# Whole-table loads, a two-block lead and re-cut loop prologues in the node-block and edge passes

A Trainium2 kernel in raw Bass, reviewed for correctness before it was run.

## The reference

~~~python
import numpy as np
import jax
import jax.numpy as jnp
def _softmax(x, axis=-1):
    return jax.nn.softmax(x, axis=axis)
def _gelu(x):
    return jax.nn.gelu(x, approximate=True)
def _silu(x):
    return jax.nn.silu(x)
def _sigmoid(x):
    return jax.nn.sigmoid(x)
def _layernorm(x, axis=-1, eps=1e-05):
    m = jnp.mean(x, axis=axis, keepdims=True)
    v = jnp.var(x, axis=axis, keepdims=True)
    return (x - m) / jnp.sqrt(v + eps)
def _scatter_add(tgt, idx, src, axis=0):
    return tgt.at[idx].add(src)
def _segment_sum(src, seg, n):
    return jax.ops.segment_sum(src, seg, n)
kernel_name = 'mk_gnn_ffn_d1_gnn_r32_a14cb3'
def setup_inputs(seed: int=0):
    np.random.seed(seed)
    _w = jnp.asarray
    def _rec_inputs():
        import jax
        import jax.numpy as jnp
        _gk = jax.random.key(seed)
        x = -0.0003713 + 1 * jax.random.normal(jax.random.fold_in(_gk, 1), (3125, 256), jnp.float32)
        src = jax.random.randint(jax.random.fold_in(_gk, 2), (50000,), 0, 3125, jnp.int32)
        dst = jax.random.randint(jax.random.fold_in(_gk, 3), (50000,), 0, 3125, jnp.int32)
        _o = jnp.argsort(dst, stable=True)
        src = src[_o]
        dst = dst[_o]
        edge_attr_194 = 0.000189139 + 1.00015 * jax.random.normal(jax.random.fold_in(_gk, 11), (50000, 194), jnp.float32)
        return (x, src, dst, edge_attr_194)
    x, src, dst, edge_attr_194 = _rec_inputs()
    def _L0_gnn_setup():
        import jax, jax.numpy as jnp
        import numpy as np
        N = 50000
        E = 250000
        IN = 256
        OUT = 256
        H = 4
        C = OUT // H
        MSG = 128
        TIME = 64
        ED = MSG + TIME + 2
        def _glorot(k, shape):
            return (jax.random.normal(k, shape, jnp.float32) / np.sqrt(shape[0])).astype(jnp.float32)
        def _tconv(x, src, dst, edge_attr, Wq, bq, Wk, bk, Wv, bv, We, Ws, bs):
            n = x.shape[0]
            q = (x @ Wq + bq).reshape(n, H, C)
            k = (x @ Wk + bk).reshape(n, H, C)
            v = (x @ Wv + bv).reshape(n, H, C)
            e = (edge_attr @ We).reshape(-1, H, C)
            kj = k[src] + e
            vj = v[src] + e
            logits = jnp.einsum('ehc,ehc->eh', q[dst], kj) / np.sqrt(C)
            m = jax.lax.stop_gradient(jax.ops.segment_max(logits, dst, num_segments=n))
            ex = jnp.exp(logits - m[dst])
            denom = jax.ops.segment_sum(ex, dst, num_segments=n)
            a = ex / (denom[dst] + 1e-16)
            agg = jax.ops.segment_sum(vj * a[:, :, None], dst, num_segments=n)
            return agg.reshape(n, H * C) + x @ Ws + bs
        ks = jax.random.split(jax.random.key(seed), 16)
        z = lambda: jnp.zeros((H * C,), jnp.float32)
        inp = {'x': jax.random.normal(ks[0], (N, IN), jnp.float32), 'edge_index': jax.random.randint(ks[1], (2, E), 0, N), 'edge_attr': jax.random.normal(ks[2], (E, ED), jnp.float32), 'Wq1': _glorot(ks[3], (IN, H * C)), 'bq1': z(), 'Wk1': _glorot(ks[4], (IN, H * C)), 'bk1': z(), 'Wv1': _glorot(ks[5], (IN, H * C)), 'bv1': z(), 'We1': _glorot(ks[6], (ED, H * C)), 'Ws1': _glorot(ks[7], (IN, H * C)), 'bs1': z(), 'Wq2': _glorot(ks[8], (OUT, H * C)), 'bq2': z(), 'Wk2': _glorot(ks[9], (OUT, H * C)), 'bk2': z(), 'Wv2': _glorot(ks[10], (OUT, H * C)), 'bv2': z(), 'We2': _glorot(ks[11], (ED, H * C)), 'Ws2': _glorot(ks[12], (OUT, H * C)), 'bs2': z()}
        return inp
    _L0_gnn_all = _L0_gnn_setup()
    _L0_gnn_in = {k: v for k, v in _L0_gnn_all.items() if k in ('Wq1', 'bq1', 'Wk1', 'bk1', 'Wv1', 'bv1', 'We1', 'Ws1', 'bs1', 'Wq2', 'bq2', 'Wk2', 'bk2', 'Wv2', 'bv2', 'We2', 'Ws2', 'bs2')}
    del _L0_gnn_all
    def _L0_ffn_setup():
        import jax, jax.numpy as jnp
        import numpy as np
        B, S, D, E, H, K = (4, 128, 256, 8, 512, 2)
        key = jax.random.key(seed)
        ks = jax.random.split(key, 6)
        x = jax.random.normal(ks[0], (B, S, D), jnp.float32)
        Wg = jax.random.normal(ks[1], (D, E), jnp.float32) * 0.02
        bg = jnp.zeros((E,), jnp.float32)
        W1 = jax.random.normal(ks[2], (E, D, H), jnp.float32) * 0.02
        b1 = jnp.zeros((E, H), jnp.float32)
        W2 = jax.random.normal(ks[3], (E, H, D), jnp.float32) * 0.02
        b2 = jnp.zeros((E, D), jnp.float32)
        return {'x': x, 'Wg': Wg, 'bg': bg, 'W1': W1, 'b1': b1, 'W2': W2, 'b2': b2}
    _L0_ffn_all = _L0_ffn_setup()
    _L0_ffn_in = {k: v for k, v in _L0_ffn_all.items() if k in ('Wg', 'bg', 'W1', 'b1', 'W2', 'b2')}
    del _L0_ffn_all
    return {'x': x, 'src': src, 'dst': dst, 'edge_attr_194': edge_attr_194, 'L0_gnn_Wq1': _L0_gnn_in['Wq1'], 'L0_gnn_bq1': _L0_gnn_in['bq1'], 'L0_gnn_Wk1': _L0_gnn_in['Wk1'], 'L0_gnn_bk1': _L0_gnn_in['bk1'], 'L0_gnn_Wv1': _L0_gnn_in['Wv1'], 'L0_gnn_bv1': _L0_gnn_in['bv1'], 'L0_gnn_We1': _L0_gnn_in['We1'], 'L0_gnn_Ws1': _L0_gnn_in['Ws1'], 'L0_gnn_bs1': _L0_gnn_in['bs1'], 'L0_gnn_Wq2': _L0_gnn_in['Wq2'], 'L0_gnn_bq2': _L0_gnn_in['bq2'], 'L0_gnn_Wk2': _L0_gnn_in['Wk2'], 'L0_gnn_bk2': _L0_gnn_in['bk2'], 'L0_gnn_Wv2': _L0_gnn_in['Wv2'], 'L0_gnn_bv2': _L0_gnn_in['bv2'], 'L0_gnn_We2': _L0_gnn_in['We2'], 'L0_gnn_Ws2': _L0_gnn_in['Ws2'], 'L0_gnn_bs2': _L0_gnn_in['bs2'], 'L0_ffn_Wg': _L0_ffn_in['Wg'], 'L0_ffn_bg': _L0_ffn_in['bg'], 'L0_ffn_W1': _L0_ffn_in['W1'], 'L0_ffn_b1': _L0_ffn_in['b1'], 'L0_ffn_W2': _L0_ffn_in['W2'], 'L0_ffn_b2': _L0_ffn_in['b2']}
def reference(x, src, dst, edge_attr_194, L0_gnn_Wq1, L0_gnn_bq1, L0_gnn_Wk1, L0_gnn_bk1, L0_gnn_Wv1, L0_gnn_bv1, L0_gnn_We1, L0_gnn_Ws1, L0_gnn_bs1, L0_gnn_Wq2, L0_gnn_bq2, L0_gnn_Wk2, L0_gnn_bk2, L0_gnn_Wv2, L0_gnn_bv2, L0_gnn_We2, L0_gnn_Ws2, L0_gnn_bs2, L0_ffn_Wg, L0_ffn_bg, L0_ffn_W1, L0_ffn_b1, L0_ffn_W2, L0_ffn_b2):
    import jax
    import jax.numpy as jnp
    def _L0_gnn_ref(x, edge_index, edge_attr, Wq1, bq1, Wk1, bk1, Wv1, bv1, We1, Ws1, bs1, Wq2, bq2, Wk2, bk2, Wv2, bv2, We2, Ws2, bs2):
        import jax, jax.numpy as jnp
        import numpy as np
        N = 50000
        E = 250000
        IN = 256
        OUT = 256
        H = 4
        C = OUT // H
        MSG = 128
        TIME = 64
        ED = MSG + TIME + 2
        def _glorot(k, shape):
            return (jax.random.normal(k, shape, jnp.float32) / np.sqrt(shape[0])).astype(jnp.float32)
        def _tconv(x, src, dst, edge_attr, Wq, bq, Wk, bk, Wv, bv, We, Ws, bs):
            n = x.shape[0]
            q = (x @ Wq + bq).reshape(n, H, C)
            k = (x @ Wk + bk).reshape(n, H, C)
            v = (x @ Wv + bv).reshape(n, H, C)
            e = (edge_attr @ We).reshape(-1, H, C)
            kj = k[src] + e
            vj = v[src] + e
            logits = jnp.einsum('ehc,ehc->eh', q[dst], kj) / np.sqrt(C)
            m = jax.lax.stop_gradient(jax.ops.segment_max(logits, dst, num_segments=n))
            ex = jnp.exp(logits - m[dst])
            denom = jax.ops.segment_sum(ex, dst, num_segments=n)
            a = ex / (denom[dst] + 1e-16)
            agg = jax.ops.segment_sum(vj * a[:, :, None], dst, num_segments=n)
            return agg.reshape(n, H * C) + x @ Ws + bs
        src, dst = (edge_index[0], edge_index[1])
        h = jax.nn.relu(_tconv(x, src, dst, edge_attr, Wq1, bq1, Wk1, bk1, Wv1, bv1, We1, Ws1, bs1))
        return _tconv(h, src, dst, edge_attr, Wq2, bq2, Wk2, bk2, Wv2, bv2, We2, Ws2, bs2)
    def _L0_ffn_ref(x, Wg, bg, W1, b1, W2, b2):
        import jax, jax.numpy as jnp
        import numpy as np
        B, S, D, E, H, K = (4, 128, 256, 8, 512, 2)
        Bv, Sv, Dv = x.shape
        gate_scores = x @ Wg + bg
        _, idx = jax.lax.top_k(gate_scores, K)
        mask = jax.nn.one_hot(idx, E, dtype=x.dtype).sum(axis=-2)
        xf = x.reshape(-1, Dv)
        mf = mask.reshape(-1, E)
        h = jax.nn.gelu(jnp.einsum('td,edh->teh', xf, W1) + b1[None], approximate=False)
        y = jnp.einsum('teh,ehd->ted', h, W2) + b2[None]
        out = jnp.einsum('ted,te->td', y, mf)
        return out.reshape(Bv, Sv, Dv)
    edge_index = jnp.stack([src, dst])
    x = x + _L0_gnn_ref(_layernorm(x, axis=-1), edge_index, edge_attr_194, L0_gnn_Wq1, L0_gnn_bq1, L0_gnn_Wk1, L0_gnn_bk1, L0_gnn_Wv1, L0_gnn_bv1, L0_gnn_We1, L0_gnn_Ws1, L0_gnn_bs1, L0_gnn_Wq2, L0_gnn_bq2, L0_gnn_Wk2, L0_gnn_bk2, L0_gnn_Wv2, L0_gnn_bv2, L0_gnn_We2, L0_gnn_Ws2, L0_gnn_bs2)
    x = x + _L0_ffn_ref(_layernorm(x, axis=-1)[None], L0_ffn_Wg, L0_ffn_bg, L0_ffn_W1, L0_ffn_b1, L0_ffn_W2, L0_ffn_b2)[0]
    return x
_drawn_inputs = setup_inputs
def setup_inputs(seed=0):
    import zlib
    import numpy as np
    out = dict(_drawn_inputs(seed))
    spreads = {'L0_gnn_bq1': (0.0, 0.1),
     'L0_gnn_bk1': (0.0, 0.8),
     'L0_gnn_bv1': (0.0, 0.1),
     'L0_gnn_bs1': (0.0, 0.1),
     'L0_gnn_bq2': (0.0, 0.1),
     'L0_gnn_bk2': (0.0, 0.8),
     'L0_gnn_bv2': (0.0, 0.1),
     'L0_gnn_bs2': (0.0, 0.1),
     'L0_ffn_bg': (0.0, 0.1),
     'L0_ffn_b1': (0.0, 0.339),
     'L0_ffn_b2': (0.0, 0.1)}
    factors = {}
    for name, (base, spread) in spreads.items():
        noise = np.random.default_rng([zlib.crc32(name.encode()), seed]).standard_normal(out[name].shape)
        drawn = base * np.exp(spread * noise) if base else spread * noise
        out[name] = jnp.asarray(drawn.astype(out[name].dtype))
    for name, factor in factors.items():
        out[name] = (out[name] * factor).astype(out[name].dtype)
    return out
~~~

## The kernel before

This version passed the check below.

Parts that the change does not touch are left out, as marked.

~~~python
from contextlib import ExitStack
import numpy as np
import concourse.bass as bass
from concourse import mybir
from concourse.alu_op_type import AluOpType as ALU
P = 128
N, D, H, C = 3125, 256, 4, 64
NB = -(-N // P)
NP = NB * P
E_REAL, ED = 50000, 194
G = 14
PAIRS = G // 2
T = 392
HALVES = T // G
EDGES = T * P
ED0, ED1 = P, ED - P
HW = C + 1
ROW = H * HW + H
MAXAT = H * HW
SLOT = 4 + 2 * D
KAT, VAT = 4, 4 + D
NULL = EDGES
CH, CR = 4, T // 4
XN, XD, XH = 8, 256, 512
HC = XH // P
GT = 5
GN = GT * P
LOW = -1e30
INV = 1.0 / 8.0
EPS = 1e-5
ACT = mybir.ActivationFunctionType
AX = mybir.AxisListType
# ... lines 33 to 37 left out
class Chain:
    def __init__(self, eng, sem, passed=None):
        self.eng, self.sem, self.passed, self.base, self.n = eng, sem, passed, 0, 0
    def after(self, ins, alone=False):
        ins.then_inc(self.sem, 1)
        self.n += 1
        if alone:
            wait_alone(self.eng, self.sem, self.base + self.n, self.passed)
        else:
            self.eng.wait_ge(self.sem, self.base + self.n)
def wait_alone(eng, sem, value, passed):
    eng.wait_ge(sem, value)
    eng.sem_inc(passed, 1)
def kernel_program(nc, a):
    with ExitStack() as ctx:
        dram = lambda name, shape: nc.dram_tensor(name, shape, F32, kind="Internal").ap()
        tables = {"kv": dram("kv_table", (NP, 2 * D)), "q": dram("q_table", (NP, D)),
                  "skip": dram("skip_table", (NP, D)), "part": dram("partials", (EDGES + 1 + T, ROW))}
        keep = lambda name, shape, dt=F32: ctx.enter_context(nc.sbuf_tensor(name, shape, dt))
# ... lines 57 to 80 left out
def setup(nc, a, tables, k):
    with ExitStack() as ctx:
        sb = lambda name, shape, dt=F32: ctx.enter_context(nc.sbuf_tensor("su_" + name, shape, dt))
        sem = lambda name: ctx.enter_context(nc.semaphore("su_" + name))
# ... lines 85 to 90 left out
        U = 8
# ... lines 92 to 100 left out
        ps = ctx.enter_context(nc.psum_tensor("su_ps", [P, 512], F32))
        ps2 = ctx.enter_context(nc.psum_tensor("su_ps2", [P, 512], F32))
        ps3 = ctx.enter_context(nc.psum_tensor("su_ps3", [P, 512], F32))
# ... lines 104 to 107 left out
        def _(sp):
            sp.dma_start(dcol[:], a["dst_cols"]).then_inc(s_in, 16)
            for h in range(H):
                sp.dma_start(drow[h * G:(h + 1) * G], a["dst"].rearrange("(u t e) -> t u e", t=G, e=P)
                             ).then_inc(s_in, 16)
            sp.dma_start(dlb[:], a["dst_last"][None, :].to_broadcast([CR, T])).then_inc(s_in, 16)
            sp.dma_start(dlc[:], a["dst_last_cols"]).then_inc(s_in, 16)
            sp.dma_start(dl4[:], a["dst_last"][None, :].to_broadcast([H, T])).then_inc(s_in, 16)
            sp.wait_ge(s_null, 2)
            sp.dma_start(tables["part"][NULL:NULL + 1], null[:]).then_inc(s_nulled, 16)
            sp.wait_ge(s_nulled, 16)
        @block.gpsimd
# ... lines 120 to 137 left out
        def _(v):
            c = Chain(v, s_v)
            nc.vector.memset(null[:, 0:MAXAT], 0.0).then_inc(s_null, 1)
            nc.vector.memset(null[:, MAXAT:ROW], LOW).then_inc(s_null, 1)
            c.after(nc.vector.memset(zero[:], 0.0))
            v.wait_ge(s_in, 16 * 8)
            c.after(nc.vector.tensor_copy(k["dst_col"][:], dcol[:]))
            c.after(nc.vector.tensor_single_scalar(lo_i[:], dcol[:], P - 1, ALU.bitwise_and))
            c.after(nc.vector.tensor_single_scalar(hi_i[:], dcol[:], 7, ALU.arith_shift_right))
            c.after(nc.vector.tensor_copy(lo[:], lo_i[:]))
            c.after(nc.vector.tensor_copy(hi[:], hi_i[:]))
            v.wait_ge(s_pool, 9)
            c.after(nc.vector.tensor_copy(iota_b[:], iota_p[:]))
            nc.vector.tensor_tensor(hot_hi[:], hi[:].unsqueeze(2).to_broadcast([P, T, NB]),
                                    iota_p[:, None, 0:NB].to_broadcast([P, T, NB]), ALU.is_equal
                                    ).then_inc(s_hot, 1)
            for i in range(U):
                nc.vector.tensor_scalar(hot_lo[:, i], iota_b[:], lo[:, i:i + 1], None, ALU.is_equal
                                        ).then_inc(s_hot, 1)
            with v.Fori(1, T // U) as it:
                for i in range(U):
                    v.wait_ge(s_mm, it * U + (i - U + 1))
                    nc.vector.tensor_scalar(hot_lo[:, i], iota_b[:], lo[:, ds(it * U + i, 1)], None, ALU.is_equal
                                            ).then_inc(s_hot, 1)
            c.after(nc.vector.memset(k["new_fwd"][:], 0.0))
            c.after(nc.vector.memset(k["new_bwd"][:], 0.0))
            c.after(nc.vector.tensor_tensor(k["new_fwd"][:, :, 1:P], drow[:, :, 1:P], drow[:, :, 0:P - 1],
                                            ALU.not_equal))
            c.after(nc.vector.tensor_scalar(k["new_fwd"][:], k["new_fwd"][:], LOW, None, ALU.mult))
            c.after(nc.vector.tensor_copy(k["new_bwd"][:, :, 1:P], k["new_fwd"][:, :, P - 1:0:-1]))
            dl_b = dlb[:, None, :].to_broadcast([CR, CH, T])
            dl_c = dlc[:].unsqueeze(2).to_broadcast([CR, CH, T])
            same = hot_hi[0:CR].rearrange("p t n -> p (t n)")[:, 0:CH * T].rearrange("p (c t) -> p c t", c=CH)
# ... lines 171 to 174 left out
            c.after(nc.vector.tensor_tensor(k["chain_new"][:, 1:T], dl4[:, 1:T], dl4[:, 0:T - 1], ALU.not_equal))
            c.after(nc.vector.tensor_scalar(k["chain_new"][:], k["chain_new"][:], LOW, None, ALU.mult))
            nc.vector.tensor_copy(cnt[:], ps[:, 0:NB]).then_inc(s_cnt, 1)
            v.wait_ge(s_cum, 2)
            c.after(nc.vector.tensor_copy(tot[:], ps3[:, 0:NB]))
            c.after(nc.vector.tensor_tensor_scan(off[:], tot[:], zero[:], 0.0, ALU.add, ALU.add))
            c.after(nc.vector.tensor_tensor(off[:], off[:], tot[:], ALU.subtract))
            c.after(nc.vector.tensor_tensor(cum[:], ps2[:, 0:NB], off[:], ALU.add))
            v.wait_ge(s_cnt, 1)
            c.after(nc.vector.tensor_scalar(g1[:], cnt[:], 0.0, None, ALU.is_gt))
            c.after(nc.vector.tensor_scalar(t1[:], cum[:], -1.0, None, ALU.add))
            c.after(nc.vector.tensor_copy(ti[:], t1[:]))
            c.after(nc.vector.tensor_scalar(t1[:], t1[:], -float(NULL), None, ALU.add))
            c.after(nc.vector.tensor_tensor(t1[:], t1[:], g1[:], ALU.mult))
            c.after(nc.vector.tensor_scalar(t1[:], t1[:], float(NULL), None, ALU.add))
            c.after(nc.vector.tensor_copy(k["row_end"][:], t1[:]))
            c.after(nc.vector.tensor_scalar(t2[:], cum[:], -1.0, 0.0, ALU.add, ALU.max))
            c.after(nc.vector.tensor_copy(ti[:], t2[:]))
            c.after(nc.vector.tensor_single_scalar(ti[:], ti[:], 7, ALU.arith_shift_right))
# ... lines 194 to 198 left out
            c.after(nc.vector.tensor_tensor(t2[:], t2[:], tf[:], ALU.mult))
            c.after(nc.vector.tensor_scalar(t2[:], t2[:], float(NULL), None, ALU.add))
            c.after(nc.vector.tensor_copy(k["row_before"][:], t2[:]))
        @block.tensor
        def _(te):
            def count(n, i):
                te.wait_ge(s_hot, n + 2)
                hi_rows = hot_hi[:, n] if isinstance(n, int) else hot_hi[:, ds(n, 1)].rearrange("p t n -> p (t n)")
                nc.tensor.matmul(ps[:, 0:NB], hot_lo[:, i], hi_rows, start=first(n), stop=last(n)).then_inc(s_mm, 1)
            first = lambda n: isinstance(n, int) and n == 0
            last = lambda n: isinstance(n, int) and n == T - 1
            for i in range(U):
                count(i, i)
            with te.Fori(1, T // U - 1) as it:
                for i in range(U):
                    count(it * U + i, i)
            for i in range(U):
                count(T - U + i, i)
            te.wait_ge(s_cnt, 1)
            nc.tensor.matmul(ps2[:, 0:NB], tri[:], cnt[:], start=True, stop=True).then_inc(s_cum, 1)
            nc.tensor.matmul(ps3[:, 0:NB], ones[:], cnt[:], start=True, stop=True).then_inc(s_cum, 1)
def each(eng, step):
    step(0, 0, 1)
    with eng.Fori(0, (NB - 1) // 2) as it:
        step(it * 2 + 1, 1, it + 1)
        step(it * 2 + 2, 0, it + 2)
def later(j):
    return not isinstance(j, int) or j >= 2
def block_of(ap, j):
    if isinstance(j, int):
        return ap[:, j]
    return ap[:, ds(j, 1)].rearrange("p o d -> p (o d)")
def rows_of(table, j):
    return table[ds(j * P, P)] if not isinstance(j, int) else table[j * P:(j + 1) * P]
def node_blocks(nc, a, tables, k, kind):
    gather, proj, norm = kind != "first", kind != "last", kind != "middle"
    layer = 1 if kind == "first" else 2
    with ExitStack() as ctx:
        sb = lambda name, shape, dt=F32: ctx.enter_context(nc.sbuf_tensor(kind + "_" + name, shape, dt))
        sem = lambda name: ctx.enter_context(nc.semaphore(kind + "_" + name))
        ps_turn = ctx.enter_context(nc.psum_tensor(kind + "_turn", [P, 2, 512], F32))
        ps_out = ctx.enter_context(nc.psum_tensor(kind + "_out", [P, 2, 2, 512], F32))
        z, zT = sb("z", [P, 2, D]), sb("zT", [P, 2, 2, P])
        s_w, s_vec, s_z, s_turn, s_zT, s_mm, s_out = (
            sem(n) for n in ("weights", "vec", "z", "turned", "zT", "products", "outs"))
        s_in = [sem(f"in{i}") for i in range(2)]
        s_passed, s_ppassed = sem("passed"), sem("ppassed")
        if gather:
            skip, part = sb("skip", [P, 2, D]), sb("part", [P, 2, 2, ROW])
            idx = sb("idx", [P, 2, 2], U32)
            mx, dm, sc = sb("mx", [P, H]), sb("dm", [P, 2, H]), sb("sc", [P, 2, H])
            scaled, den = sb("scaled", [P, 2, H, HW]), sb("den", [P, H])
            joined = sb("joined", [P, D])
            s_idx, s_dm, s_sc = sem("idx"), sem("dm"), sem("sc")
            s_part = [sem(f"part{i}") for i in range(2)]
        if norm:
            xin = sb("x", [P, 2, D])
            stats, mv, rs, std = sb("stats", [P, 6]), sb("mv", [P, 2]), sb("rs", [P, 1]), sb("std", [P, 1])
            s_var, s_std = sem("var"), sem("std")
        if proj:
            w, bias = sb("w", [P, 2, 4 * D]), sb("bias", [P, 4 * D])
            outs = sb("outs", [P, 2, 4 * D])
            s_st = [sem(f"stored{i}") for i in range(2)]
        else:
            wg, bg, b2 = sb("wg", [P, 2, XN]), sb("bg", [P, XN]), sb("b2", [XN, D])
            sco, top = sb("sco", [P, XN]), sb("top", [P, 8])
            at_i, at_f, iota = sb("at_i", [P, 8], U32), sb("at_f", [P, 8]), sb("iota", [P, XN])
            hit, gT = sb("hit", [P, 2, XN]), sb("gT", [XN, P])
            s_iota, s_gate, s_hit, s_hitT, s_gT, s_mb, s_x1 = (
                sem(n) for n in ("iota", "gvec", "hit", "hitT", "gT", "maskb2", "x1"))
        loads = 16 * (int(norm) + int(gather))
        block = ctx.enter_context(nc.Block())
        @block.sync
        def _(sp):
            if proj:
                sp.dma_start(w[:], a[f"w{layer}"].rearrange("(c p) n -> p c n", p=P)).then_inc(s_w, 16)
                sp.dma_start(bias[:], a[f"bias{layer}"][None, :].to_broadcast([P, 4 * D])).then_inc(s_w, 16)
            else:
                sp.dma_start(wg[:], a["wg"].rearrange("(c p) n -> p c n", p=P)).then_inc(s_w, 16)
                sp.dma_start(bg[:], a["bg"][None, :].to_broadcast([P, XN])).then_inc(s_w, 16)
                sp.dma_start(b2[:], a["b2"]).then_inc(s_w, 16)
            def load(j, s):
                if norm:
                    sp.dma_start(xin[:, s], rows_of(a["x"], j)).then_inc(s_in[s], 16)
                if gather:
                    sp.dma_start(skip[:, s], rows_of(tables["skip"], j)).then_inc(s_in[s], 16)
            def store(j, s):
                sp.wait_ge(s_out, j + 1)
                for t, c0, c1 in (("kv", 0, 2 * D), ("q", 2 * D, 3 * D), ("skip", 3 * D, 4 * D)):
                    sp.dma_start(rows_of(tables[t], j), outs[:, s, c0:c1]).then_inc(s_st[s], 16)
            load(0, 0)
            load(1, 1)
            if proj:
                store(0, 0)
            with sp.Fori(0, (NB - 1) // 2 - 1) as it:
                sp.wait_ge(s_z, it * 2 + 1)
                load(it * 2 + 2, 0)
                if proj:
                    store(it * 2 + 1, 1)
                sp.wait_ge(s_z, it * 2 + 2)
                load(it * 2 + 3, 1)
                if proj:
                    store(it * 2 + 2, 0)
            sp.wait_ge(s_z, NB - 2)
            load(NB - 1, 0)
            if proj:
                store(NB - 2, 1)
                store(NB - 1, 0)
                sp.wait_ge(s_st[0], 48 * (NB // 2 + 1))
                sp.wait_ge(s_st[1], 48 * (NB // 2))
        @block.gpsimd
        def _(pool):
            if kind == "last":
                nc.gpsimd.iota(iota[:], pattern=[[1, XN]], base=0, channel_multiplier=0,
                               allow_small_or_imprecise_dtypes=True).then_inc(s_iota, 1)
            if gather:
                def step(j, s, use):
                    if later(j):
                        pool.wait_ge(s_z, j - 1)
                    col = slice(j, j + 1) if isinstance(j, int) else ds(j, 1)
                    nc.gpsimd.tensor_copy(idx[:, s, 0:1], k["row_end"][:, col]).then_inc(s_idx, 1)
                    nc.gpsimd.tensor_copy(idx[:, s, 1:2], k["row_before"][:, col]).then_inc(s_idx, 1)
                    wait_alone(pool, s_idx, j * 2 + 2, s_ppassed)
                    for r in range(2):
                        nc.gpsimd.indirect_dma_start(
                            part[:, s, r], None, tables["part"],
                            bass.IndirectOffsetOnAxis(idx[:, s, r:r + 1], 0)).then_inc(s_part[s], 16)
                each(pool, step)
        FRONT = {"first": 3, "middle": 6, "last": 11}[kind]
        BACK = 6
        @block.vector
        def _(v):
            c = Chain(v, s_vec, s_passed)
            def front(j, s, use):
                c.base, c.n = j * FRONT, 0
                v.wait_ge(s_in[s], use * loads)
                if later(j):
                    v.wait_ge(s_turn, j - 1)
                src = xin[:, s] if norm else None
                if gather:
                    v.wait_ge(s_part[s], use * 32)
                    c.after(nc.vector.tensor_tensor(mx[:], part[:, s, 0, MAXAT:ROW], part[:, s, 1, MAXAT:ROW],
                                                    ALU.max))
                    nc.vector.tensor_tensor(dm[:], part[:, s, :, MAXAT:ROW],
                                            mx[:, None, :].to_broadcast([P, 2, H]), ALU.subtract
                                            ).then_inc(s_dm, 1)
                    v.wait_ge(s_sc, j + 1)
                    c.after(nc.vector.tensor_tensor(
                        scaled[:], part[:, s, :, 0:MAXAT].rearrange("p r (h c) -> p r h c", h=H),
                        sc[:].unsqueeze(3).to_broadcast([P, 2, H, HW]), ALU.mult))
                    c.after(nc.vector.tensor_tensor(scaled[:, 0], scaled[:, 0], scaled[:, 1], ALU.add))
                    c.after(nc.vector.tensor_scalar(den[:], scaled[:, 0, :, C], 1e-16, None, ALU.add))
                    c.after(nc.vector.reciprocal(den[:], den[:]))
                    c.after(nc.vector.tensor_tensor(
                        joined[:].rearrange("p (h c) -> p h c", h=H), scaled[:, 0, :, 0:C],
                        den[:].unsqueeze(2).to_broadcast([P, H, C]), ALU.mult))
                    if kind == "middle":
                        nc.vector.tensor_tensor(z[:, s], joined[:], skip[:, s], ALU.add).then_inc(s_z, 1)
                    else:
                        c.after(nc.vector.tensor_tensor(joined[:], joined[:], skip[:, s], ALU.add))
                        src = block_of(k["x1"], j)
                        c.after(nc.vector.tensor_tensor(src, joined[:], xin[:, s], ALU.add), alone=True)
                if kind == "first":
                    wait_alone(v, s_in[s], use * loads, s_passed)
                if norm:
                    c.after(nc.vector.bn_stats(stats[:], src), alone=True)
                    c.after(nc.vector.bn_aggr(mv[:], stats[:]))
                    nc.vector.tensor_scalar(rs[:], mv[:, 1:2], EPS, None, ALU.add).then_inc(s_var, 1)
                    v.wait_ge(s_std, j + 1)
                    c.after(nc.vector.reciprocal(rs[:], std[:]))
                    nc.vector.tensor_scalar(z[:, s], src, mv[:, 0:1], rs[:, 0:1], ALU.subtract, ALU.mult
                                            ).then_inc(s_z, 1)
                assert c.n == FRONT, c.n
            def back_proj(j, s, use):
                v.wait_ge(s_mm, j + 1)
                if later(j):
                    v.wait_ge(s_st[s], (use - 1) * 48)
                nc.vector.tensor_tensor(outs[:, s], ps_out[:, s].rearrange("p b n -> p (b n)"), bias[:], ALU.add
                                        ).then_inc(s_out, 1)
            def back_gate(j, s, use):
                v.wait_ge(s_mm, j + 1)
                g.base, g.n = j * BACK, 0
                g.after(nc.vector.tensor_tensor(sco[:], ps_out[:, s, 0, 0:XN], bg[:], ALU.add), alone=True)
                g.after(nc.vector.max(top[:], sco[:]), alone=True)
                g.after(nc.vector.max_index(at_i[:], top[:], sco[:]))
                g.after(nc.vector.tensor_copy(at_f[:], at_i[:]))
                g.after(nc.vector.tensor_scalar(hit[:, 0], iota[:], at_f[:, 0:1], None, ALU.is_equal))
                g.after(nc.vector.tensor_scalar(hit[:, 1], iota[:], at_f[:, 1:2], None, ALU.is_equal))
                nc.vector.tensor_tensor(block_of(k["gate"], j), hit[:, 0], hit[:, 1], ALU.add)
                nc.vector.tensor_tensor(hit[:, 0], hit[:, 0], hit[:, 1], ALU.add).then_inc(s_hit, 1)
                v.wait_ge(s_hitT, j + 1)
                nc.vector.tensor_copy(gT[:], ps_out[0:XN, s, 0, P:2 * P]).then_inc(s_gT, 1)
                v.wait_ge(s_mb, j + 1)
                nc.vector.tensor_tensor(block_of(k["x1"], j), block_of(k["x1"], j), ps_out[:, s, 1, 0:D], ALU.add
                                        ).then_inc(s_x1, 1)
            v.wait_ge(s_w, 32 if proj else 48)
            if not proj:
                g = Chain(v, s_gate, s_passed)
                v.wait_ge(s_iota, 1)
            back = back_proj if proj else back_gate
            front(0, 0, 1)
            with v.Fori(0, (NB - 1) // 2) as it:
                front(it * 2 + 1, 1, it + 1)
                back(it * 2, 0, it + 1)
                front(it * 2 + 2, 0, it + 2)
                back(it * 2 + 1, 1, it + 1)
            back(NB - 1, 0, NB // 2 + 1)
        @block.scalar
        def _(act):
            def step(j, s, use):
                if gather:
                    act.wait_ge(s_dm, j + 1)
                    nc.scalar.activation(sc[:], dm[:], ACT.Exp, scale=INV).then_inc(s_sc, 1)
                if norm:
                    act.wait_ge(s_var, j + 1)
                    nc.scalar.activation(std[:], rs[:], ACT.Sqrt).then_inc(s_std, 1)
                act.wait_ge(s_turn, j + 1)
                turned = ps_turn[:, s, 0:D].rearrange("p (c n) -> p c n", c=2)
                if kind == "last":
                    nc.scalar.copy(k["xfT"][:, :, ds(j * P, P) if not isinstance(j, int) else slice(0, P)], turned)
                if later(j):
                    act.wait_ge(s_mm, j - 1)
                nc.scalar.activation(zT[:, s], turned, ACT.Relu if kind == "middle" else ACT.Copy
                                     ).then_inc(s_zT, 1)
            each(act, step)
        @block.tensor
        def _(te):
            def turn(j, s):
                te.wait_ge(s_z, j + 1)
                if later(j):
                    te.wait_ge(s_zT, j - 1)
                nc.tensor.transpose(ps_turn[:, s, 0:P], z[:, s, 0:P], k["ident"][:])
                nc.tensor.transpose(ps_turn[:, s, P:D], z[:, s, P:D], k["ident"][:]).then_inc(s_turn, 1)
            def products(j, s, look_back=True):
                te.wait_ge(s_zT, j + 1)
                if look_back:
                    te.wait_ge(s_out if proj else s_x1, j - 1)
                if proj:
                    for b in range(2):
                        for c in range(2):
                            mm = nc.tensor.matmul(ps_out[:, s, b], zT[:, s, c], w[:, c, b * 512:(b + 1) * 512],
                                                  start=(c == 0), stop=(c == 1))
                    mm.then_inc(s_mm, 1)
                else:
                    for c in range(2):
                        mm = nc.tensor.matmul(ps_out[:, s, 0, 0:XN], zT[:, s, c], wg[:, c],
                                              start=(c == 0), stop=(c == 1))
                    mm.then_inc(s_mm, 1)
                    te.wait_ge(s_hit, j + 1)
                    nc.tensor.transpose(ps_out[0:XN, s, 0, P:2 * P], hit[:, 0], k["ident"][:]).then_inc(s_hitT, 1)
                    te.wait_ge(s_gT, j + 1)
                    nc.tensor.matmul(ps_out[:, s, 1, 0:D], gT[:], b2[:], start=True, stop=True).then_inc(s_mb, 1)
            te.wait_ge(s_w, 32 if proj else 48)
            turn(0, 0)
            turn(1, 1)
            products(0, 0, look_back=False)
            with te.Fori(0, (NB - 1) // 2 - 1) as it:
                turn(it * 2 + 2, 0)
                products(it * 2 + 1, 1)
                turn(it * 2 + 3, 1)
                products(it * 2 + 2, 0)
            turn(NB - 1, 0)
            products(NB - 2, 1)
            products(NB - 1, 0)
def edge_pass(nc, a, tables, k, layer):
    with ExitStack() as ctx:
        nm = f"e{layer}_"
        sb = lambda name, shape, dt=F32: ctx.enter_context(nc.sbuf_tensor(nm + name, shape, dt))
        sem = lambda name: ctx.enter_context(nc.semaphore(nm + name))
        ps = lambda name, shape: ctx.enter_context(nc.psum_tensor(nm + name, shape, F32))
# ... lines 469 to 479 left out
        seg = sb("seg", [P, 2, 2, P])
        res = sb("res", [P, 2, G, ROW])
        s_w, s_zero, s_e, s_ee, s_prod, s_lg, s_lT, s_scan, s_mT, s_diff, s_w8, s_seg, s_wv, s_sum, s_res, s_max, s_mcol = (
            sem(n) for n in ("weights", "zeroed", "e", "eInSbuf", "prod", "logits", "turned", "scan", "maxT",
                             "diff", "expw", "seg", "weighted", "sums", "res", "maxBack", "maxcol"))
        s_ld = [sem(f"loaded{i}") for i in range(2)]
        s_tpassed, s_ppassed = sem("tpassed"), sem("ppassed")
        s_dr = [sem(f"drow{i}") for i in range(2)]
        s_g = [sem(f"gathered{i}") for i in range(2)]
        s_st = [sem(f"stored{i}") for i in range(2)]
        block = ctx.enter_context(nc.Block())
        LD = 64
        def stages(eng, stage):
            stage(0, 0, 0, True, False)
            stage(1, 1, 0, True, True)
            with eng.Fori(1, HALVES // 2 - 1) as i:
                stage(i * 2, 0, i, True, True)
                stage(i * 2 + 1, 1, i, True, True)
            last = HALVES // 2 - 1
            stage(HALVES - 2, 0, last, True, True)
            stage(HALVES - 1, 1, last, True, True)
            stage(HALVES, 0, last + 1, False, True)
        def stored(par, half2):
            return half2 - 1 if par == 0 else half2
        def pair_slot(par, p):
            return (PAIRS * par + p) % 2
        def pair_use(par, half2, p):
            return half2 * PAIRS + ((PAIRS * par + p) // 2 + 1)
        @block.sync
        def _(sp):
            w_dram = a[f"we{layer}"]
            sp.wait_ge(s_zero, 2)
            sp.dma_start(we[:, 0], w_dram[0:ED0]).then_inc(s_w, 16)
            sp.dma_start(we[0:ED1, 1], w_dram[ED0:ED]).then_inc(s_w, 16)
            def cols(ap, u, n):
                return ap[:, u * n:(u + 1) * n] if isinstance(u, int) else ap[:, ds(u * n, n)]
            def load(u, par):
                sp.dma_start(ft[:, par, 0], cols(a["ft"][0:ED0], u, G * P)).then_inc(s_ld[par], 16)
                sp.dma_start(ft[0:ED1, par, 1], cols(a["ft"][ED0:ED], u, G * P)).then_inc(s_ld[par], 16)
                sp.dma_start(si[:, par], cols(a["src_cols"], u, G)).then_inc(s_ld[par], 16)
                sp.dma_start(qi[:, par], cols(a["dst_cols"], u, G)).then_inc(s_ld[par], 16)
            def stage(u, par, half2, has_a, has_c):
                if isinstance(u, int) and u == 0:
                    load(0, 0)
                if has_c:
                    sp.wait_ge(s_lg, u * PAIRS)
                if has_a and not (isinstance(u, int) and u == HALVES - 1):
                    load(u + 1, 1 - par)
                if has_a:
                    if not (isinstance(u, int) and u < 2):
                        sp.wait_ge(s_seg, (u - 1) * PAIRS)
                    row = a["dst"][u * G * P:(u + 1) * G * P] if isinstance(u, int) else a["dst"][ds(u * G * P, G * P)]
                    sp.dma_start(drow[:, par], row[None, :].to_broadcast([P, G * P])).then_inc(s_dr[par], 16)
                if has_c:
                    sp.wait_ge(s_res, u * PAIRS)
                    sp.wait_ge(s_mcol, u)
                    lo = (u - 1) * (G * P)
                    rows = tables["part"][lo:lo + G * P] if isinstance(u, int) else tables["part"][ds(lo, G * P)]
                    sp.dma_start(rows.rearrange("(t p) w -> p t w", p=P), res[:, 1 - par]).then_inc(s_st[1 - par], 16)
            stages(sp, stage)
            for i in range(2):
                sp.wait_ge(s_st[i], 16 * (HALVES // 2))
        @block.gpsimd
        def _(pool):
            nc.gpsimd.memset(we[:], 0.0).then_inc(s_zero, 1)
            nc.gpsimd.memset(ft[:, :, 1], 0.0).then_inc(s_zero, 1)
            def stage(u, par, half2, has_a, has_c):
                if not has_a:
                    return
                wait_alone(pool, s_ld[par], half2 * LD + LD, s_ppassed)
                for p in range(PAIRS):
# ... lines 551 to 554 left out
                    for i in range(2):
                        nc.gpsimd.indirect_dma_start(
                            qg[:, slot, i], None, tables["q"],
                            bass.IndirectOffsetOnAxis(qi[:, par, 2 * p + i:2 * p + i + 1].bitcast(U32), 0)
                        ).then_inc(s_g[slot], 16)
                    wait_alone(pool, s_ee, pair + 1, s_ppassed)
                    for i in range(2):
                        nc.gpsimd.indirect_dma_start(
                            work[:, par, 2 * p + i, KAT:SLOT], None, tables["kv"],
                            bass.IndirectOffsetOnAxis(si[:, par, 2 * p + i:2 * p + i + 1].bitcast(U32), 0),
                            compute_op=ALU.add).then_inc(s_g[slot], 16)
            stages(pool, stage)
        @block.tensor
        def _(te):
# ... lines 569 to 579 left out
            def sums(u, par, p):
# ... lines 581 to 586 left out
                for i in range(2):
                    mm = nc.tensor.matmul(ps_s[:, slot, i, 0:MAXAT], seg[:, slot, i],
                                          work[:, 1 - par, 2 * p + i, 0:MAXAT], start=True, stop=True)
                mm.then_inc(s_sum, 1)
            def stage(u, par, half2, has_a, has_c):
                if has_a:
                    te.wait_ge(s_ld[par], half2 * LD + LD)
# ... lines 594 to 609 left out
        def _(act):
            def copy_e(u, par, p):
# ... lines 612 to 615 left out
                nc.scalar.copy(
                    work[:, par, 2 * p:2 * p + 2, KAT:SLOT].rearrange("p t (o d) -> p t o d", o=2),
                    ps_e[:, pair_slot(par, p), :, None, :].to_broadcast([P, 2, 2, D])).then_inc(s_ee, 1)
            def stage(u, par, half2, has_a, has_c):
                if has_a:
                    copy_e(u, par, 0)
# ... lines 622 to 638 left out
        def _(v):
# ... lines 640 to 670 left out
            def weigh(u, par, p):
# ... lines 672 to 681 left out
                nc.vector.tensor_tensor(
                    rows[:, :, :, 0:C], work[:, 1 - par, 2 * p:2 * p + 2, VAT:SLOT].rearrange(
                        "p t (h c) -> p t h c", h=H),
                    rows[:, :, :, C:HW].to_broadcast([P, 2, H, C]), ALU.mult).then_inc(s_wv, 1)
            def stage(u, par, half2, has_a, has_c):
                if has_c:
                    maxima(u, par, half2)
# ... lines 689 to 702 left out
def chain_pass(nc, a, tables, k, layer):
    with ExitStack() as ctx:
        nm = f"c{layer}_"
        sb = lambda name, shape, dt=F32: ctx.enter_context(nc.sbuf_tensor(nm + name, shape, dt))
        sem = lambda name: ctx.enter_context(nc.semaphore(nm + name))
        ps = lambda name, shape: ctx.enter_context(nc.psum_tensor(nm + name, shape, F32))
# ... lines 709 to 718 left out
        def _(sp):
            rows = tables["part"][0:EDGES].rearrange("(c r p) w -> p r c w", c=CH, p=P)
            sp.dma_start(last[:], rows[P - 1]).then_inc(s_in, 16)
            sp.wait_ge(s_out, CH)
            sp.wait_ge(s_m, 1)
# ... lines 724 to 727 left out
        def _(te):
            te.wait_ge(s_in, 16)
            for c in range(CH):
                tr = nc.tensor.transpose(ps_t[0:H, c * CR:(c + 1) * CR], last[:, c, MAXAT:ROW],
# ... lines 732 to 782 left out
def experts(nc, a, k):
    with ExitStack() as ctx:
        sb = lambda name, shape, dt=F32: ctx.enter_context(nc.sbuf_tensor("x_" + name, shape, dt))
        sem = lambda name: ctx.enter_context(nc.semaphore("x_" + name))
        ps = lambda name, shape: ctx.enter_context(nc.psum_tensor("x_" + name, shape, F32))
# ... lines 788 to 795 left out
        block = ctx.enter_context(nc.Block())
        def turns(eng, turn):
            for n in range(2):
                turn(n, n, 0, 0, n)
# ... lines 800 to 807 left out
        def _(sp):
            sp.dma_start(b1[:], a["b1_cols"]).then_inc(s_b1, 16)
            def turn(n, s, use, g, e):
                if not isinstance(n, int):
                    sp.wait_ge(s_y, n * GT - GT)
# ... lines 813 to 819 left out
            sp.dma_start(a["out"][0:full * P].rearrange("(b p) d -> p b d", p=P), k["x1"][:, 0:full]
                         ).then_inc(s_out, 16)
            sp.dma_start(a["out"][full * P:N], k["x1"][0:N - full * P, full]).then_inc(s_out, 16)
            sp.wait_ge(s_out, 32)
        @block.tensor
        def _(te):
            def turn(n, s, use, g, e):
                te.wait_ge(s_wt[s], use * 32 + 32)
                for hc in range(HC):
                    if not isinstance(n, int) or n * HC + hc >= 2:
# ... lines 830 to 847 left out
        def _(act):
            act.wait_ge(s_b1, 16)
            def turn(n, s, use, g, e):
                for hc in range(HC):
                    act.wait_ge(s_h, n * HC + hc + 1)
# ... lines 853 to 859 left out
        def _(v):
            def turn(n, s, use, g, e):
                for b in range(GT):
                    v.wait_ge(s_y, n * GT + b + 1)
# ... lines 864 to 869 left out
                    nc.vector.scalar_tensor_tensor(out=x1, in0=ps_y[:, (s * GT + b) % 2, 0:XD], scalar=m, in1=x1,
                                                   op0=ALU.mult, op1=ALU.add).then_inc(s_acc, 1)
            turns(v, turn)
def kernel(x, src, dst, edge_attr_194, **w):
# ... lines 874 to 896 left out
    aps = {n[3:]: nc.dram_tensor(n, v.shape, mybir.dt.from_np(v.dtype), kind="ExternalInput").ap()
           for n, v in arrays.items()}
    aps["out"] = nc.dram_tensor("out", (N, D), F32, kind="ExternalOutput").ap()
# ... lines 900 to 903 left out
~~~

## The change

The node-block passes stop loading x and skip one block at a time. They bring in the whole table with two DMAs per tensor, blocks 0 to 2 first and the rest behind, and in the last pass x lands directly in the resident `x1` buffer. VectorE now runs its front half two blocks ahead of its back half, so the PE, ScalarE and store work of a block overlaps more. The first trips of the loops in `each`, `stages` and the PE program are unrolled with constant indices, and the loops start later.

~~~diff
--- before.py
+++ after.py
@@ -218,17 +218,21 @@
             nc.tensor.matmul(ps2[:, 0:NB], tri[:], cnt[:], start=True, stop=True).then_inc(s_cum, 1)
             nc.tensor.matmul(ps3[:, 0:NB], ones[:], cnt[:], start=True, stop=True).then_inc(s_cum, 1)
 def each(eng, step):
     step(0, 0, 1)
-    with eng.Fori(0, (NB - 1) // 2) as it:
+    step(1, 1, 1)
+    step(2, 0, 2)
+    with eng.Fori(1, (NB - 1) // 2) as it:
         step(it * 2 + 1, 1, it + 1)
         step(it * 2 + 2, 0, it + 2)
 def later(j):
     return not isinstance(j, int) or j >= 2
 def block_of(ap, j):
     if isinstance(j, int):
         return ap[:, j]
     return ap[:, ds(j, 1)].rearrange("p o d -> p (o d)")
+def blocks(table):
+    return table.rearrange("(b p) d -> p b d", p=P)
 def rows_of(table, j):
     return table[ds(j * P, P)] if not isinstance(j, int) else table[j * P:(j + 1) * P]
 def node_blocks(nc, a, tables, k, kind):
     gather, proj, norm = kind != "first", kind != "last", kind != "middle"
@@ -243,17 +247,17 @@
             sem(n) for n in ("weights", "vec", "z", "turned", "zT", "products", "outs"))
         s_in = [sem(f"in{i}") for i in range(2)]
         s_passed, s_ppassed = sem("passed"), sem("ppassed")
         if gather:
-            skip, part = sb("skip", [P, 2, D]), sb("part", [P, 2, 2, ROW])
+            skip, part = sb("skip", [P, NB, D]), sb("part", [P, 2, 2, ROW])
             idx = sb("idx", [P, 2, 2], U32)
             mx, dm, sc = sb("mx", [P, H]), sb("dm", [P, 2, H]), sb("sc", [P, 2, H])
             scaled, den = sb("scaled", [P, 2, H, HW]), sb("den", [P, H])
             joined = sb("joined", [P, D])
             s_idx, s_dm, s_sc = sem("idx"), sem("dm"), sem("sc")
             s_part = [sem(f"part{i}") for i in range(2)]
         if norm:
-            xin = sb("x", [P, 2, D])
+            xin = k["x1"] if kind == "last" else sb("x", [P, NB, D])
             stats, mv, rs, std = sb("stats", [P, 6]), sb("mv", [P, 2]), sb("rs", [P, 1]), sb("std", [P, 1])
             s_var, s_std = sem("var"), sem("std")
         if proj:
             w, bias = sb("w", [P, 2, 4 * D]), sb("bias", [P, 4 * D])
@@ -276,35 +280,19 @@
             else:
                 sp.dma_start(wg[:], a["wg"].rearrange("(c p) n -> p c n", p=P)).then_inc(s_w, 16)
                 sp.dma_start(bg[:], a["bg"][None, :].to_broadcast([P, XN])).then_inc(s_w, 16)
                 sp.dma_start(b2[:], a["b2"]).then_inc(s_w, 16)
-            def load(j, s):
+            for part_of, lo, hi in ((0, 0, 3), (1, 3, NB)):
                 if norm:
-                    sp.dma_start(xin[:, s], rows_of(a["x"], j)).then_inc(s_in[s], 16)
+                    sp.dma_start(xin[:, lo:hi], blocks(a["x"])[:, lo:hi]).then_inc(s_in[part_of], 16)
                 if gather:
-                    sp.dma_start(skip[:, s], rows_of(tables["skip"], j)).then_inc(s_in[s], 16)
+                    sp.dma_start(skip[:, lo:hi], blocks(tables["skip"])[:, lo:hi]).then_inc(s_in[part_of], 16)
             def store(j, s):
                 sp.wait_ge(s_out, j + 1)
                 for t, c0, c1 in (("kv", 0, 2 * D), ("q", 2 * D, 3 * D), ("skip", 3 * D, 4 * D)):
                     sp.dma_start(rows_of(tables[t], j), outs[:, s, c0:c1]).then_inc(s_st[s], 16)
-            load(0, 0)
-            load(1, 1)
             if proj:
-                store(0, 0)
-            with sp.Fori(0, (NB - 1) // 2 - 1) as it:
-                sp.wait_ge(s_z, it * 2 + 1)
-                load(it * 2 + 2, 0)
-                if proj:
-                    store(it * 2 + 1, 1)
-                sp.wait_ge(s_z, it * 2 + 2)
-                load(it * 2 + 3, 1)
-                if proj:
-                    store(it * 2 + 2, 0)
-            sp.wait_ge(s_z, NB - 2)
-            load(NB - 1, 0)
-            if proj:
-                store(NB - 2, 1)
-                store(NB - 1, 0)
+                each(sp, lambda j, s, use: store(j, s))
                 sp.wait_ge(s_st[0], 48 * (NB // 2 + 1))
                 sp.wait_ge(s_st[1], 48 * (NB // 2))
         @block.gpsimd
         def _(pool):
@@ -330,12 +318,13 @@
         def _(v):
             c = Chain(v, s_vec, s_passed)
             def front(j, s, use):
                 c.base, c.n = j * FRONT, 0
-                v.wait_ge(s_in[s], use * loads)
+                if isinstance(j, int) and j == 0:
+                    v.wait_ge(s_in[0], loads)
                 if later(j):
                     v.wait_ge(s_turn, j - 1)
-                src = xin[:, s] if norm else None
+                src = block_of(xin, j) if norm else None
                 if gather:
                     v.wait_ge(s_part[s], use * 32)
                     c.after(nc.vector.tensor_tensor(mx[:], part[:, s, 0, MAXAT:ROW], part[:, s, 1, MAXAT:ROW],
                                                     ALU.max))
@@ -352,15 +341,12 @@
                     c.after(nc.vector.tensor_tensor(
                         joined[:].rearrange("p (h c) -> p h c", h=H), scaled[:, 0, :, 0:C],
                         den[:].unsqueeze(2).to_broadcast([P, H, C]), ALU.mult))
                     if kind == "middle":
-                        nc.vector.tensor_tensor(z[:, s], joined[:], skip[:, s], ALU.add).then_inc(s_z, 1)
+                        nc.vector.tensor_tensor(z[:, s], joined[:], block_of(skip, j), ALU.add).then_inc(s_z, 1)
                     else:
-                        c.after(nc.vector.tensor_tensor(joined[:], joined[:], skip[:, s], ALU.add))
-                        src = block_of(k["x1"], j)
-                        c.after(nc.vector.tensor_tensor(src, joined[:], xin[:, s], ALU.add), alone=True)
-                if kind == "first":
-                    wait_alone(v, s_in[s], use * loads, s_passed)
+                        c.after(nc.vector.tensor_tensor(joined[:], joined[:], block_of(skip, j), ALU.add))
+                        c.after(nc.vector.tensor_tensor(src, joined[:], src, ALU.add), alone=True)
                 if norm:
                     c.after(nc.vector.bn_stats(stats[:], src), alone=True)
                     c.after(nc.vector.bn_aggr(mv[:], stats[:]))
                     nc.vector.tensor_scalar(rs[:], mv[:, 1:2], EPS, None, ALU.add).then_inc(s_var, 1)
@@ -396,13 +382,22 @@
                 g = Chain(v, s_gate, s_passed)
                 v.wait_ge(s_iota, 1)
             back = back_proj if proj else back_gate
             front(0, 0, 1)
-            with v.Fori(0, (NB - 1) // 2) as it:
+            front(1, 1, 1)
+            front(2, 0, 2)
+            back(0, 0, 1)
+            v.wait_ge(s_in[1], loads)
+            front(3, 1, 2)
+            back(1, 1, 1)
+            with v.Fori(2, (NB - 1) // 2) as it:
+                front(it * 2, 0, it + 1)
+                back(it * 2 - 2, 0, it)
                 front(it * 2 + 1, 1, it + 1)
-                back(it * 2, 0, it + 1)
-                front(it * 2 + 2, 0, it + 2)
-                back(it * 2 + 1, 1, it + 1)
+                back(it * 2 - 1, 1, it)
+            front(NB - 1, 0, NB // 2 + 1)
+            back(NB - 3, 0, NB // 2)
+            back(NB - 2, 1, NB // 2)
             back(NB - 1, 0, NB // 2 + 1)
         @block.scalar
         def _(act):
             def step(j, s, use):
@@ -428,11 +423,11 @@
                 if later(j):
                     te.wait_ge(s_zT, j - 1)
                 nc.tensor.transpose(ps_turn[:, s, 0:P], z[:, s, 0:P], k["ident"][:])
                 nc.tensor.transpose(ps_turn[:, s, P:D], z[:, s, P:D], k["ident"][:]).then_inc(s_turn, 1)
-            def products(j, s, look_back=True):
+            def products(j, s):
                 te.wait_ge(s_zT, j + 1)
-                if look_back:
+                if later(j):
                     te.wait_ge(s_out if proj else s_x1, j - 1)
                 if proj:
                     for b in range(2):
                         for c in range(2):
@@ -450,10 +445,14 @@
                     nc.tensor.matmul(ps_out[:, s, 1, 0:D], gT[:], b2[:], start=True, stop=True).then_inc(s_mb, 1)
             te.wait_ge(s_w, 32 if proj else 48)
             turn(0, 0)
             turn(1, 1)
-            products(0, 0, look_back=False)
-            with te.Fori(0, (NB - 1) // 2 - 1) as it:
+            products(0, 0)
+            turn(2, 0)
+            products(1, 1)
+            turn(3, 1)
+            products(2, 0)
+            with te.Fori(1, (NB - 1) // 2 - 1) as it:
                 turn(it * 2 + 2, 0)
                 products(it * 2 + 1, 1)
                 turn(it * 2 + 3, 1)
                 products(it * 2 + 2, 0)
@@ -491,15 +490,14 @@
         LD = 64
         def stages(eng, stage):
             stage(0, 0, 0, True, False)
             stage(1, 1, 0, True, True)
+            stage(2, 0, 1, True, True)
             with eng.Fori(1, HALVES // 2 - 1) as i:
-                stage(i * 2, 0, i, True, True)
                 stage(i * 2 + 1, 1, i, True, True)
-            last = HALVES // 2 - 1
-            stage(HALVES - 2, 0, last, True, True)
-            stage(HALVES - 1, 1, last, True, True)
-            stage(HALVES, 0, last + 1, False, True)
+                stage(i * 2 + 2, 0, i + 1, True, True)
+            stage(HALVES - 1, 1, HALVES // 2 - 1, True, True)
+            stage(HALVES, 0, HALVES // 2, False, True)
         def stored(par, half2):
             return half2 - 1 if par == 0 else half2
         def pair_slot(par, p):
             return (PAIRS * par + p) % 2
~~~

## The check

The check is the build for the chip, then a run in the instruction-level simulator with its race detector on. The run must end, and the outputs must be finite and agree with the reference within bounds. The ways it can end:

A. it passes
B. a data race: two accesses to the same memory (SBUF, PSUM or DRAM) that nothing orders, a PSUM bank conflict among them
C. a semaphore race: a wait that different increments can meet, or an increment or clear that is not ordered with a wait and can change what the wait sees
D. deadlock or hang: instructions wait on each other for ever, whether the build finds the cycle, the simulator stops, or the run times out
E. NaN or inf turns up in an output or on the way
F. wrong values: finite, but they differ from the reference by more than the check allows
G. a read of memory that was never written or still holds another tile's data, or an access out of bounds
H. the build refuses the kernel: no space, an operand or instruction that the hardware rules do not allow, or a check of the builder such as low-precision accumulation
I. the chip stops the program with an error

## The review, before the run

**Trip counts (NB = 25, HALVES = 28).**
- `each` runs 0, 1, 2, then `it` 1..11 gives 3..24. Safe.
- VectorE fronts are 0..3, 4..23, 24. Backs are 0, 1, 2..21, 22, 23, 24. Each `use` equals j//2+1. Safe.
- PE turns are 0..3, 4..23, 24. Products are 0..2, 3..22, 23, 24. Safe.
- `stages` runs 0, 1, 2, then 3..26, 27, 28, with half2 = u//2. Safe.

**Loads.** `s_in[0]` and `s_in[1]` each receive exactly `loads`. They are waited for once, before front 0 and before front 3. Safe.

**DRAM skip in "middle".** `store(j)` waits for `s_out >= j + 1`, which follows front(j) and therefore the load that covers block j. The load of blocks 3..24 is disjoint from stores 0..2. Safe.

**Buffer reuse.**
- `z`: front(j) waits for `s_turn >= j - 1`.
- `ps_turn`: turn(j) waits for `s_zT >= j - 1`.
- `ps_out`: products(j) waits for `s_out` or `s_x1 >= j - 1`.
- `outs`: back(2) waits for 48.
- All safe.

**Deadlock in "last".** products(0) holds the PE until back(0), which follows front(2). Front(2) needs ScalarE step 2, and so step 1, and so turn(1). Turn(1) is issued before products(0). The same holds for each later j. Safe.

**Space.** `skip` and `x` cost 25,600 bytes per partition each, which fits beside the visible buffers. `FRONT` counts of 3, 6 and 11 still hold.

**Doubtful 1: waits that land on `bn_stats`.** The old code had `if kind == "first": wait_alone(v, s_in[s], use * loads, s_passed)` immediately before `bn_stats`. It repeated a wait already made, so its only effect was to put a `sem_inc` between the wait and `bn_stats`.

The visible code does this consistently. The wait before `bn_stats`, `bn_aggr`, `max`, `max_index` and the indirect DMAs of the node pass goes through `wait_alone` or `alone=True`. Waits before `tensor_tensor`, `tensor_scalar` or `tensor_copy` do not. That pattern reads as a build limit on those instructions carrying a wait, most likely one whose value sits in a register.

The change deletes the separator. In "first", `v.wait_ge(s_in[0], loads)` now stands directly before `bn_stats` for j = 0. Inside the loop the register-valued `v.wait_ge(s_turn, j - 1)` does so for every j. "last" keeps its separator through `alone=True`. No page states such a limit, so this is inferred from the code. If it is real, the build stops before anything runs.

**Doubtful 2: `xfT` columns.** ScalarE's step is unchanged: `k["xfT"][:, :, ds(j * P, P) if not isinstance(j, int) else slice(0, P)]`. The `slice(0, P)` was right only while 0 was the sole constant j. `each` now calls `step(1, 1, 1)` and `step(2, 0, 2)` with Python ints.

In "last", blocks 0, 1 and 2 therefore all write columns 0..127, and columns 128..383 are never written. Block 0's tokens get block 2's activations. `experts` then multiplies unwritten, NaN-filled columns for tokens 128..383. No visible line clears `xfT`. This alone rules out a pass once the program runs.

The three overwrites are on one in-order engine.

The other helpers (`rows_of`, `block_of`, the pool's `col`) handle constant j in general.

**Least trust.** For the first failure, the `s_turn` wait directly before `bn_stats` in "first". For a certain failure later on, the `slice(0, P)` of `xfT`.

A 2%, B 8%, C 3%, D 3%, E 24%, F 3%, G 14%, H 42%, I 1%

Forecast: H.

## The result

The version read memory that it had not written, or went out of bounds.

~~~text
RuntimeError: Attempt to read data for sbuf tensor xfT (id: 100) accessed memory that's potentially conflicting with
  - e2_ft (line 465, 
~~~

## The repair

A later version passed the same check. Against the failing version:

~~~diff
--- before.py
+++ after.py
@@ -404,19 +404,19 @@
                 if gather:
                     act.wait_ge(s_dm, j + 1)
                     nc.scalar.activation(sc[:], dm[:], ACT.Exp, scale=INV).then_inc(s_sc, 1)
                 if norm:
                     act.wait_ge(s_var, j + 1)
                     nc.scalar.activation(std[:], rs[:], ACT.Sqrt).then_inc(s_std, 1)
                 act.wait_ge(s_turn, j + 1)
                 turned = ps_turn[:, s, 0:D].rearrange("p (c n) -> p c n", c=2)
                 if kind == "last":
-                    nc.scalar.copy(k["xfT"][:, :, ds(j * P, P) if not isinstance(j, int) else slice(0, P)], turned)
+                    nc.scalar.copy(k["xfT"][:, :, ds(j * P, P) if not isinstance(j, int) else slice(j * P, j * P + P)], turned)
                 if later(j):
                     act.wait_ge(s_mm, j - 1)
                 nc.scalar.activation(zT[:, s], turned, ACT.Relu if kind == "middle" else ACT.Copy
                                      ).then_inc(s_zT, 1)
             each(act, step)
         @block.tensor
         def _(te):
             def turn(j, s):
                 te.wait_ge(s_z, j + 1)
~~~

## Why

**The fault.** ScalarE's step in the last node pass writes the transposed, normalised block into `xfT` with this line:

`nc.scalar.copy(k["xfT"][:, :, ds(j * P, P) if not isinstance(j, int) else slice(0, P)], turned)`

For a symbolic `j` the destination is columns j*128 to j*128+127. For any Python int it is columns 0 to 127, whatever the int is. That was correct while `each` made one constant call, `step(0, 0, 1)`, and its loop began at trip 0.

The change left this line alone but altered `each`. It added `step(1, 1, 1)` and `step(2, 0, 2)` and started the loop at `it` = 1. With NB = 25 the writes become:

- j = 0, 1, 2 (ints): columns 0..127, three times.
- j = 3..24 (symbolic, `it` 1..11): columns 384..3199.
- Columns 128..383: no write at all.

**How the message comes about.** `edge_pass` names its tensors with `nm = f"e{layer}_"` and allocates them in its own `ExitStack`. `e2_ft` is therefore the feature buffer of the second edge pass, released when that pass ends. The message shows that `xfT` shares bytes with it. Bytes of `e2_ft` that neither `xfT` nor another tensor overwrote since still count as `e2_ft`'s.

A later read of `xfT` met such bytes, and the simulator refused it. The consumer is presumably the expert matmuls, since the first group of GN = 640 tokens would span the gap of 128..383. Those lines are left out, and the message as printed does not name the reading instruction or its columns.

There is a second harm that the run did not reach. Columns 0..127 would hold block 2's activations in place of block 0's, so tokens 0..127 would have had wrong values too (not run).

**The repair.** One expression changes: `slice(0, P)` becomes `slice(j * P, j * P + P)`. Constants 0, 1 and 2 now write columns 0..127, 128..255 and 256..383. With the loop's 384..3199 this covers all 3200 columns once. It cures the fault and does not merely silence the check: the gap closes, the overwriting of block 0 ends, and the check, which compares values, passed.

**What has nothing to do with it.** The repaired version keeps everything else in the change. That includes the whole-table loads, `x1` used as `xin`, the two-block lead on VectorE, the re-cut `stages` and the deleted `wait_alone(v, s_in[s], use * loads, s_passed)` before `bn_stats`. All of it passed, so none of it is a fault under this check.

**Not settled.** **The three copies.** The three copies into the same columns carry no increment of their own, but the `s_var` wait between the first two depends on the first copy: step 1's `Exp` comes after that copy on ScalarE and raises `s_sc`, for which VectorE waits before it raises `s_var`. Nothing printed shows that the race detector reported them.

## On a chip

By the code, yes: the writes of blocks 1 and 2 go to the wrong columns whatever the checker does, so the experts would take block 2's activations for tokens 0..127 and leftover bytes for tokens 128..383, and the output rows 0..383 would be wrong. This rests on the index arithmetic in the code and on `experts` reading `xfT` by token, in lines that are left out; no chip run is shown.

## The review in hindsight

The review named the cause exactly under "Doubtful 2", down to columns 128..383 and block 2's data standing in block 0's place, but chose another letter.

The first wrong step was ranking "Doubtful 1" above it. From the habit of using `wait_alone` before `bn_stats`, the review inferred a build limit, admitted that "No page states such a limit", and still gave H 42%. The repaired version keeps the bare `v.wait_ge(s_turn, j - 1)` in front of `bn_stats` in the first pass, and it passes. No visible line refuted the guess beforehand, but it was a guess set against a fault proved by arithmetic, which the review itself called "certain".

The second step was the split between E and G. The review wrote that columns "are never written" and then called them "NaN-filled". Its E 24% against G 14% leaned on fresh memory and on a NaN as the first symptom. A read of memory that was never written, or that still holds another tile's data, is case G by its wording. `edge_pass` allocates its tensors in its own `ExitStack`, so its bytes can be handed on to a later tensor. Handed-on bytes point to G; fresh memory, which the simulator fills with NaN, is case G too by that wording when it is read. Where `xfT` is allocated is in lines that are left out, so the code as printed did not settle which history applied.

## What to carry to other kernels

When a loop is peeled or unrolled, so that new trips pass Python ints, look in every callee for branches such as `isinstance(j, int)` and test them with each new constant: a branch written for j = 0 alone may hold a fixed index. Then list the ranges written over all trips and see that they cover everything that is later read, and that no trip overwrites another's range unless it is meant to. In SBUF that is handed on between passes, a gap in that cover can show up in the simulator as a read of an earlier tile's bytes, and not necessarily as NaN.
